# Rebalancing GpSimd and Vector work across the expert pipeline, the middle block and layer-0 attention

A Trainium2 kernel in raw Bass, reviewed for correctness before it was run.

## The reference

~~~python
import numpy as np
import jax
import jax.numpy as jnp
def _softmax(x, axis=-1):
    return jax.nn.softmax(x, axis=axis)
def _gelu(x):
    return jax.nn.gelu(x, approximate=True)
def _silu(x):
    return jax.nn.silu(x)
def _sigmoid(x):
    return jax.nn.sigmoid(x)
def _layernorm(x, axis=-1, eps=1e-05):
    m = jnp.mean(x, axis=axis, keepdims=True)
    v = jnp.var(x, axis=axis, keepdims=True)
    return (x - m) / jnp.sqrt(v + eps)
def _scatter_add(tgt, idx, src, axis=0):
    return tgt.at[idx].add(src)
def _segment_sum(src, seg, n):
    return jax.ops.segment_sum(src, seg, n)
kernel_name = 'mk_recurrent_d2_jaxref_r8_bce96d'
def setup_inputs(seed: int=0):
    np.random.seed(seed)
    _w = jnp.asarray
    def _L0_attn_setup():
        import jax, jax.numpy as jnp
        import numpy as np
        D_MODEL = 128
        N_HEADS = 16
        D_HEAD = D_MODEL // N_HEADS
        RPE_HIDDEN = 32
        def _rpe_bias(T, w1, b1, w2, b2):
            pos = jnp.arange(T, dtype=jnp.float32)
            rel = pos[:, None] - pos[None, :]
            rel = jnp.sign(rel) * jnp.log1p(jnp.abs(rel))
            h = jax.nn.relu(rel[..., None] * w1[0] + b1)
            bias = h @ w2 + b2
            return jnp.transpose(bias, (2, 0, 1))
        key = jax.random.key(seed)
        ks = jax.random.split(key, 8)
        B, T = (2, 256)
        s = lambda fan_in: 1.0 / np.sqrt(fan_in)
        return {'x': jax.random.normal(ks[0], (B, T, D_MODEL), dtype=jnp.float32), 'w_qkv': jax.random.uniform(ks[1], (D_MODEL, 3 * D_MODEL), jnp.float32, -s(D_MODEL), s(D_MODEL)), 'b_qkv': jnp.zeros((3 * D_MODEL,), jnp.float32), 'w_out': jax.random.uniform(ks[2], (D_MODEL, D_MODEL), jnp.float32, -s(D_MODEL), s(D_MODEL)), 'b_out': jnp.zeros((D_MODEL,), jnp.float32), 'w1_rpe': jax.random.uniform(ks[3], (1, RPE_HIDDEN), jnp.float32, -1.0, 1.0), 'b1_rpe': jax.random.uniform(ks[4], (RPE_HIDDEN,), jnp.float32, -1.0, 1.0), 'w2_rpe': jax.random.uniform(ks[5], (RPE_HIDDEN, N_HEADS), jnp.float32, -s(RPE_HIDDEN), s(RPE_HIDDEN)), 'b2_rpe': jnp.zeros((N_HEADS,), jnp.float32)}
    _L0_attn_in = _L0_attn_setup()
    def _L0_ffn_setup():
        import jax, jax.numpy as jnp
        import numpy as np
        ALPHA = 1.702
        LIMIT = 7.0
        TOP_K = 2
        key = jax.random.key(seed)
        ks = jax.random.split(key, 4)
        B, S, H, E, I = (2, 128, 128, 8, 256)
        return {'hidden_states': jax.random.normal(ks[0], (B, S, H), jnp.float32), 'router_weight': jax.random.normal(ks[1], (E, H), jnp.float32), 'router_bias': jnp.zeros((E,), jnp.float32), 'gate_up_proj': jax.random.normal(ks[2], (E, H, 2 * I), jnp.float32) * 0.02, 'gate_up_bias': jnp.zeros((E, 2 * I), jnp.float32), 'down_proj': jax.random.normal(ks[3], (E, I, H), jnp.float32) * 0.02, 'down_bias': jnp.zeros((E, H), jnp.float32)}
    _L0_ffn_in = _L0_ffn_setup()
    def _L1_attn_setup():
        import jax, jax.numpy as jnp
        import numpy as np
        B, S, D, H = (2, 256, 128, 16)
        HD = D // H
        key = jax.random.key(seed)
        ks = jax.random.split(key, 5)
        x = jax.random.normal(ks[0], (B, S, D), dtype=jnp.float32)
        qk_w = jax.random.normal(ks[1], (D, 2 * D), dtype=jnp.float32) * 0.02
        qk_b = jnp.zeros((2 * D,), dtype=jnp.float32)
        v_w = jax.random.normal(ks[2], (D, D), dtype=jnp.float32) * 0.02
        cproj_w = jax.random.normal(ks[3], (D, D), dtype=jnp.float32) * 0.02
        resid_gain = jnp.ones((1, H, 1, 1), dtype=jnp.float32)
        skip_gain = jnp.ones((1, H, 1, 1), dtype=jnp.float32)
        centre_gain = jnp.ones((1, H, 1, 1), dtype=jnp.float32)
        return {'x': x, 'qk_w': qk_w, 'qk_b': qk_b, 'v_w': v_w, 'cproj_w': cproj_w, 'resid_gain': resid_gain, 'skip_gain': skip_gain, 'centre_gain': centre_gain}
    _L1_attn_in = _L1_attn_setup()
    def _L1_ffn_setup():
        import jax, jax.numpy as jnp
        import numpy as np
        key = jax.random.key(seed)
        k1, k2, k3, k4, k5 = jax.random.split(key, 5)
        d_in, d_out, r = (128, 128, 32)
        x = jax.random.normal(k1, (8, 1024, d_in), dtype=jnp.float32)
        W = jax.random.normal(k2, (d_out, d_in), dtype=jnp.float32) * (1.0 / np.sqrt(d_in))
        b = jax.random.normal(k3, (d_out,), dtype=jnp.float32) * 0.01
        V_r = jax.random.normal(k4, (d_in, r), dtype=jnp.float32) * (1.0 / np.sqrt(d_in))
        C = jax.random.normal(k5, (d_out, r), dtype=jnp.float32) * (1.0 / np.sqrt(r))
        return {'x': x, 'W': W, 'b': b, 'V_r': V_r, 'C': C}
    _L1_ffn_in = _L1_ffn_setup()
    _d = {'L0_attn_x': _L0_attn_in['x'], 'L0_attn_w_qkv': _L0_attn_in['w_qkv'], 'L0_attn_b_qkv': _L0_attn_in['b_qkv'], 'L0_attn_w_out': _L0_attn_in['w_out'], 'L0_attn_b_out': _L0_attn_in['b_out'], 'L0_attn_w1_rpe': _L0_attn_in['w1_rpe'], 'L0_attn_b1_rpe': _L0_attn_in['b1_rpe'], 'L0_attn_w2_rpe': _L0_attn_in['w2_rpe'], 'L0_attn_b2_rpe': _L0_attn_in['b2_rpe'], 'L0_ffn_router_weight': _L0_ffn_in['router_weight'], 'L0_ffn_router_bias': _L0_ffn_in['router_bias'], 'L0_ffn_gate_up_proj': _L0_ffn_in['gate_up_proj'], 'L0_ffn_gate_up_bias': _L0_ffn_in['gate_up_bias'], 'L0_ffn_down_proj': _L0_ffn_in['down_proj'], 'L0_ffn_down_bias': _L0_ffn_in['down_bias'], 'L1_attn_qk_w': _L1_attn_in['qk_w'], 'L1_attn_qk_b': _L1_attn_in['qk_b'], 'L1_attn_v_w': _L1_attn_in['v_w'], 'L1_attn_cproj_w': _L1_attn_in['cproj_w'], 'L1_attn_resid_gain': _L1_attn_in['resid_gain'], 'L1_attn_skip_gain': _L1_attn_in['skip_gain'], 'L1_attn_centre_gain': _L1_attn_in['centre_gain'], 'L1_ffn_W': _L1_ffn_in['W'], 'L1_ffn_b': _L1_ffn_in['b'], 'L1_ffn_V_r': _L1_ffn_in['V_r'], 'L1_ffn_C': _L1_ffn_in['C']}
    _x0 = _d['L0_attn_x']
    _d['L0_attn_x'] = jax.random.normal(jax.random.fold_in(jax.random.key(seed), 1), (16, 256, 128), dtype=_x0.dtype)
    del _x0
    return _d
def reference(L0_attn_x, L0_attn_w_qkv, L0_attn_b_qkv, L0_attn_w_out, L0_attn_b_out, L0_attn_w1_rpe, L0_attn_b1_rpe, L0_attn_w2_rpe, L0_attn_b2_rpe, L0_ffn_router_weight, L0_ffn_router_bias, L0_ffn_gate_up_proj, L0_ffn_gate_up_bias, L0_ffn_down_proj, L0_ffn_down_bias, L1_attn_qk_w, L1_attn_qk_b, L1_attn_v_w, L1_attn_cproj_w, L1_attn_resid_gain, L1_attn_skip_gain, L1_attn_centre_gain, L1_ffn_W, L1_ffn_b, L1_ffn_V_r, L1_ffn_C):
    def _L0_attn_ref(x, w_qkv, b_qkv, w_out, b_out, w1_rpe, b1_rpe, w2_rpe, b2_rpe):
        import jax, jax.numpy as jnp
        import numpy as np
        D_MODEL = 128
        N_HEADS = 16
        D_HEAD = D_MODEL // N_HEADS
        RPE_HIDDEN = 32
        def _rpe_bias(T, w1, b1, w2, b2):
            pos = jnp.arange(T, dtype=jnp.float32)
            rel = pos[:, None] - pos[None, :]
            rel = jnp.sign(rel) * jnp.log1p(jnp.abs(rel))
            h = jax.nn.relu(rel[..., None] * w1[0] + b1)
            bias = h @ w2 + b2
            return jnp.transpose(bias, (2, 0, 1))
        B, T, C = x.shape
        qkv = x @ w_qkv + b_qkv
        q, k, v = jnp.split(qkv, 3, axis=-1)
        def heads(t):
            return jnp.transpose(t.reshape(B, T, N_HEADS, D_HEAD), (0, 2, 1, 3))
        q, k, v = (heads(q), heads(k), heads(v))
        scores = jnp.einsum('bhtd,bhsd->bhts', q, k) / np.sqrt(D_HEAD)
        scores = scores + _rpe_bias(T, w1_rpe, b1_rpe, w2_rpe, b2_rpe)[None]
        attn = jax.nn.softmax(scores, axis=-1)
        out = jnp.einsum('bhts,bhsd->bhtd', attn, v)
        out = jnp.transpose(out, (0, 2, 1, 3)).reshape(B, T, C)
        return out @ w_out + b_out
    def _L0_ffn_ref(hidden_states, router_weight, router_bias, gate_up_proj, gate_up_bias, down_proj, down_bias):
        import jax, jax.numpy as jnp
        import numpy as np
        ALPHA = 1.702
        LIMIT = 7.0
        TOP_K = 2
        B, S, H = hidden_states.shape
        E, _, two_I = gate_up_proj.shape
        I = two_I // 2
        flat = hidden_states.reshape(B * S, H)
        logits = flat @ router_weight.T + router_bias
        scores = jax.nn.softmax(logits, axis=-1)
        topk_w, topk_idx = jax.lax.top_k(scores, TOP_K)
        gu = jnp.einsum('th,ehn->ten', flat, gate_up_proj) + gate_up_bias
        gate = jnp.minimum(gu[..., :I], LIMIT)
        up = jnp.clip(gu[..., I:], -LIMIT, LIMIT)
        glu = gate * jax.nn.sigmoid(gate * ALPHA)
        act = (up + 1.0) * glu
        down = jnp.einsum('tei,eih->teh', act, down_proj) + down_bias
        gathered = jnp.take_along_axis(down, topk_idx[:, :, None], axis=1)
        out = (gathered * topk_w[:, :, None]).sum(axis=1)
        return out.reshape(B, S, H)
    def _L1_attn_ref(x, qk_w, qk_b, v_w, cproj_w, resid_gain, skip_gain, centre_gain):
        import jax, jax.numpy as jnp
        import numpy as np
        B, S, D, H = (2, 256, 128, 16)
        HD = D // H
        b, s, d = x.shape
        h, hd = (H, d // H)
        qk = x @ qk_w + qk_b
        q, k = jnp.split(qk, 2, axis=-1)
        v = x @ v_w
        q = q.reshape(b, s, h, hd).transpose(0, 2, 1, 3)
        k = k.reshape(b, s, h, hd).transpose(0, 2, 1, 3)
        v = v.reshape(b, s, h, hd).transpose(0, 2, 1, 3)
        scores = jnp.einsum('bhqd,bhkd->bhqk', q, k) / jnp.sqrt(jnp.float32(hd))
        causal = jnp.tril(jnp.ones((s, s), dtype=bool))
        neg = jnp.finfo(scores.dtype).min
        scores = jnp.where(causal, scores, neg)
        attn = jax.nn.softmax(scores, axis=-1)
        row = jnp.arange(1, s + 1, dtype=jnp.float32)
        uniform = jnp.tril(jnp.ones((s, s), dtype=jnp.float32) / row[:, None])
        eye = jnp.eye(s, dtype=jnp.float32)
        new_attn = resid_gain * attn + skip_gain * eye[None, None] - centre_gain * uniform[None, None]
        out = jnp.einsum('bhqk,bhkd->bhqd', new_attn, v)
        out = out.transpose(0, 2, 1, 3).reshape(b, s, d)
        out = out @ cproj_w
        return out
    def _L1_ffn_ref(x, W, b, V_r, C):
        import jax, jax.numpy as jnp
        import numpy as np
        base = jnp.einsum('bsd,od->bso', x, W) + b
        correction = jnp.einsum('bsr,or->bso', jnp.einsum('bsd,dr->bsr', x, V_r), C)
        return base + correction
    x = L0_attn_x
    xn = _layernorm(x, axis=-1)
    s = _L0_attn_ref(xn, L0_attn_w_qkv, L0_attn_b_qkv, L0_attn_w_out, L0_attn_b_out, L0_attn_w1_rpe, L0_attn_b1_rpe, L0_attn_w2_rpe, L0_attn_b2_rpe)
    g = _silu(_L0_ffn_ref(xn, L0_ffn_router_weight, L0_ffn_router_bias, L0_ffn_gate_up_proj, L0_ffn_gate_up_bias, L0_ffn_down_proj, L0_ffn_down_bias))
    x = x + s * g
    xn = _layernorm(x, axis=-1)
    s = _L1_attn_ref(xn, L1_attn_qk_w, L1_attn_qk_b, L1_attn_v_w, L1_attn_cproj_w, L1_attn_resid_gain, L1_attn_skip_gain, L1_attn_centre_gain)
    g = _silu(_L1_ffn_ref(xn, L1_ffn_W, L1_ffn_b, L1_ffn_V_r, L1_ffn_C))
    x = x + s * g
    return x
_drawn_inputs = setup_inputs
def setup_inputs(seed=0):
    import zlib
    import numpy as np
    out = dict(_drawn_inputs(seed))
    spreads = {'L0_attn_b_qkv': (0.0, 0.8),
     'L0_attn_b_out': (0.0, 0.8),
     'L0_attn_b2_rpe': (0.0, 2.0),
     'L0_ffn_router_bias': (0.0, 0.8),
     'L0_ffn_gate_up_bias': (0.0, 0.8),
     'L0_ffn_down_bias': (0.0, 0.8),
     'L1_attn_qk_b': (0.0, 2.0),
     'L1_attn_resid_gain': (1.0, 0.6),
     'L1_attn_skip_gain': (1.0, 0.6),
     'L1_attn_centre_gain': (1.0, 0.6)}
    factors = {'L0_attn_w_qkv': 8.0,
     'L0_attn_w_out': 8.0,
     'L0_attn_w1_rpe': 8.0,
     'L0_attn_b1_rpe': 8.0,
     'L0_attn_w2_rpe': 8.0,
     'L0_ffn_router_weight': 8.0,
     'L0_ffn_gate_up_proj': 8.0,
     'L0_ffn_down_proj': 8.0,
     'L1_attn_qk_w': 64.0,
     'L1_ffn_b': 200.0,
     'L1_attn_v_w': 8.0,
     'L1_attn_cproj_w': 8.0,
     'L1_ffn_W': 8.0,
     'L1_ffn_V_r': 8.0,
     'L1_ffn_C': 8.0}
    for name, (base, spread) in spreads.items():
        noise = np.random.default_rng([zlib.crc32(name.encode()), seed]).standard_normal(out[name].shape)
        drawn = base * np.exp(spread * noise) if base else spread * noise
        out[name] = jnp.asarray(drawn.astype(out[name].dtype))
    for name, factor in factors.items():
        out[name] = (out[name] * factor).astype(out[name].dtype)
    return out
~~~

## The kernel before

This version passed the check below.

Parts that the change does not touch are left out, as marked.

~~~python
from contextlib import ExitStack
import concourse.bass as bass
from concourse import mybir
ALU = mybir.AluOpType
ACT = mybir.ActivationFunctionType
F32 = mybir.dt.float32
BF16 = mybir.dt.bfloat16
U32 = mybir.dt.uint32
I32 = mybir.dt.int32
AX = mybir.AxisListType
P = 128
B, T, D = 16, 256, 128
H, HD = 16, 8
Q4 = 4
NT = B * T // P
E, I = 8, 256
TOPK = 2
G = 8
SLOT_TILES = NT * TOPK + E
FLIGHT = 8
SPARE = FLIGHT * P
RPE = 32
RANK = 32
ALPHA, LIMIT = 1.702, 7.0
EPS = 1e-5
QSCALE = float(HD) ** -0.5
NEG = -1.0e30
PARTS = 3
PAIRS = 6
QROWS = PAIRS * HD
REL = 512
TAB = 384
C_EYE, C_MA, C_MB = 0, P, 2 * P
C_UT = 3 * P
C_RANK = C_UT + T + P
C_FLIP = C_RANK + E
C_BEFORE = C_FLIP + 128
C_TILES = C_BEFORE + 128
C_ROWS = C_TILES + NT + SLOT_TILES
C_SPARE = C_ROWS + NT
C_ALL = C_SPARE + FLIGHT
W_LOADS, R_LOADS = 20, 5
PAIR_OF_ONES = float.fromhex("0x1.007f00p+0")
# ... lines 44 to 56 left out
def build(nc, x_in, w_qkv, b_qkv, w_out, b_out, w1_rpe, b1_rpe, w2_rpe, b2_rpe, router_w, router_b,
          gu_w, gu_b, down_w, down_b, qk_w, qk_b, v_w, cproj_w, resid, skip, centre, f_w, f_b, f_v, f_c,
          consts, rel, out):
    with ExitStack() as ctx:
        def sb(name, shape, dt=F32):
            return ctx.enter_context(nc.sbuf_tensor(name, shape, dt))
        def sem(name):
            return ctx.enter_context(nc.semaphore(name))
# ... lines 65 to 71 left out
        v.ps = ctx.enter_context(nc.psum_tensor("ps", [P, 8, 512], F32))
# ... lines 73 to 126 left out
        v.bias_f = nc.dram_tensor("bias_f", (H, REL), F32, kind="Internal")
        v.bias_r = nc.dram_tensor("bias_r", (H, REL), BF16, kind="Internal")
        v.parts_d = nc.dram_tensor("parts_d", (3, 2, PARTS, P, T), BF16, kind="Internal")
        v.bias3_d = nc.dram_tensor("bias3_d", (PARTS, 5 * E, P), BF16, kind="Internal")
        v.slots_in = nc.dram_tensor("slots_in", (SLOT_TILES * P, D + 2), F32, kind="Internal")
        v.mixed = nc.dram_tensor("mixed", (SPARE + TOPK * B * T, D), F32, kind="Internal")
        v.max_d = nc.dram_tensor("max_d", (3, PARTS, 2, H, P), BF16, kind="Internal")
# ... lines 134 to 138 left out
def setup(nc, v):
# ... lines 140 to 165 left out
    NB = H * TAB // 512
# ... lines 167 to 188 left out
    with nc.Block() as block:
        def routing(dve):
# ... lines 191 to 211 left out
            pick(L2, m2, one2)
            nc.vector.tensor_tensor(both, one1, one2, ALU.add).then_inc(chosen, 1)
            nc.vector.tensor_tensor(ew, L, wide(m1), ALU.subtract).then_inc(gaps, 1)
            nc.vector.tensor_tensor(gap, m2, m1, ALU.subtract).then_inc(gaps, 1)
# ... lines 216 to 246 left out
        def _(sp):
# ... lines 248 to 293 left out
            sp.dma_start(v.slots_in[:, :].rearrange("(t p) d -> p t d", p=P),
                         zero.unsqueeze(1).broadcast_to([P, SLOT_TILES, D + 2])).then_inc(cleared, 16)
            sp.wait_ge(cleared, 16)
        @block.gpsimd
        def _(pool):
            nc.gpsimd.memset(v.zrow[:], 0.0).then_inc(zeroed, 1)
            for buf in range(3):
                nc.gpsimd.memset(v.qs[:, buf].bitcast(F32), 0.0).then_inc(zeroed, 1)
                nc.gpsimd.memset(v.ks[:, buf].bitcast(F32), 0.0).then_inc(zeroed, 1)
            nc.gpsimd.memset(v.vpad[:], 0.0).then_inc(zeroed, 1)
            nc.gpsimd.memset(v.onespad[:], 0.0).then_inc(zeroed, 1)
            pool.wait_ge(zeroed, 9)
            for i in range(4):
                nc.gpsimd.memset(v.onespad[:, i, 8 * i:8 * i + 8], 1.0).then_inc(zeroed, 1)
            pool.wait_ge(zeroed, 13)
            nc.gpsimd.memset(v.ks[32:64].rearrange("p b h t -> p (b h t)").bitcast(F32), PAIR_OF_ONES).then_inc(zeroed, 1)
        @block.vector
        def _(dve):
# ... lines 312 to 315 left out
            dve.wait_ge(r_load, 16 * R_LOADS)
            nc.vector.tensor_scalar(hid[0:RPE, :], relb, rpc[:, 0:1], rpc[:, 1:2], ALU.mult, ALU.add).then_inc(hidden, 1)
            dve.wait_ge(hidden, 1)
            nc.vector.tensor_scalar(hid[0:RPE, :], hid[0:RPE, :], 0.0, None, ALU.max).then_inc(hidden, 1)
# ... lines 320 to 344 left out
            nc.vector.tensor_tensor(v.wvs[:].rearrange("p (h d) -> p h d", d=HD), vw,
                                    gains[:, 1, :].unsqueeze(2).broadcast_to([P, H, HD]), ALU.mult).then_inc(copied, 1)
            nc.vector.scalar_tensor_tensor(v.wv1[:, 1, :].rearrange("p (h d) -> p h d", d=HD), vw, -1.0,
                                           gains[:, 2, :].unsqueeze(2).broadcast_to([P, H, HD]),
                                           ALU.mult, ALU.mult).then_inc(copied, 1)
            dve.wait_ge(eb_load, 32)
            for c in range(PARTS):
# ... lines 352 to 357 left out
            nc.vector.tensor_copy(v.rwT[:], ps[:, 2, 8:8 + E]).then_inc(small_cp, 1)
            nc.vector.tensor_scalar(v.cols[:, 0:1], ps[:, 2, 0:1], QSCALE, None, ALU.mult).then_inc(small_cp, 1)
            nc.vector.tensor_copy(v.cols[:, 1:3], ps[:, 2, 1:3]).then_inc(small_cp, 1)
            nc.vector.tensor_scalar(v.cols[:, 3:4], ps[:, 2, 3:4], QSCALE, None, ALU.mult).then_inc(small_cp, 1)
            nc.vector.tensor_copy(v.cols[:, 4:6], ps[:, 2, 4:6]).then_inc(small_cp, 1)
            nc.vector.tensor_copy(fvT, ps[0:RANK, 2, 128:256]).then_inc(small_cp, 1)
# ... lines 364 to 436 left out
def layernorm_vector(nc, dve, v, ln, sq, rs, x_load=None):
    for half in range(2):
# ... lines 439 to 442 left out
        if x_load is not None:
            dve.wait_ge(x_load, 16 * (half + 1))
        nc.vector.tensor_reduce(s, xh, AX.X, ALU.add).then_inc(ln, 1)
        dve.wait_ge(ln, n + 1)
        nc.vector.tensor_scalar(m, s, 1.0 / D, None, ALU.mult).then_inc(ln, 1)
        dve.wait_ge(ln, n + 2)
        nc.vector.tensor_tensor(gh, xh, m.unsqueeze(2).broadcast_to([P, 16, D]), ALU.subtract).then_inc(ln, 1)
        dve.wait_ge(sq, half + 1)
        nc.vector.tensor_reduce(var, v.squares, AX.X, ALU.add).then_inc(ln, 1)
        dve.wait_ge(rs, half + 1)
        nc.vector.reciprocal(r, r).then_inc(ln, 1)
        dve.wait_ge(ln, n + 5)
        nc.vector.tensor_tensor(gh, gh, r.unsqueeze(2).broadcast_to([P, 16, D]), ALU.mult).then_inc(ln, 1)
def layernorm_scalar(nc, act, v, ln, sq, rs):
    for half in range(2):
# ... lines 458 to 461 left out
        nc.scalar.activation(v.stat[:, 2, a], v.stat[:, 1, a], ACT.Sqrt, bias=v.eps[:, 0:1], scale=1.0 / D).then_inc(rs, 1)
def pipeline(eng, body, first, loop, rounds, last, period, count):
    for k in range(first, loop):
        body(Step(k, 0, period, count))
# ... lines 466 to 470 left out
def experts(nc, v):
# ... lines 472 to 496 left out
    dn_full, y_evac = sem("ex_dn_full"), sem("ex_y_evac")
    def run(eng, body):
        pipeline(eng, body, -1, 7, 8, SLOT_TILES + 3, FLIGHT, SLOT_TILES)
    with nc.Block() as block:
        @block.sync
        def _(sp):
            def body(s):
                if s.has(1):
                    b = s.buf(1)
                    if s.has(-7):
                        turn = 16 * (s.turn(-7) + 1)
                        sp.wait_ge(y_store[b], turn if isinstance(turn, int) else sp.snap(sp.to_reg(turn)))
                    sp.dma_start(xg[:, b, :], v.slots_in[bass.ds(s.n(1) * P, P), :]).then_inc(x_load[b], 16)
            run(sp, body)
        @block.tensor
        def _(pe):
            def expert(s, d):
                return nc.tensor.value_load(v.owner[0:1, bass.ds(s.n(d), 1)], min_val=0, max_val=E - 1)
            def body(s):
                if s.has(1):
                    b = s.buf(1)
# ... lines 518 to 521 left out
                if s.has(-2):
                    b = s.buf(-2) % 2
                    pe.wait_ge(a_done, s.n(-2) + 1)
                    if s.has(-4):
                        pe.wait_ge(a_evac, s.n(-4) + 1)
                    for c in range(2):
                        mm = nc.tensor.transpose(ps[:, 4 + b, P * c:P * c + P], ac[:, b, P * c:P * c + P], eye)
                    mm.then_inc(a_full, 1)
                if s.has():
                    b = s.buf() % 2
# ... lines 532 to 535 left out
                    if s.has(-2):
                        pe.wait_ge(clipped, 2 * (s.n(-2) + 1))
                    nc.tensor.matmul(ps[:, b, :], xgT[:, b, :], wgu[:, bass.ds(e, 1), :].rearrange("p a n -> p (a n)"),
                                     start=True, stop=False)
                    nc.tensor.matmul(ps[:, b, :], onesb, gub[:, bass.ds(e, 1), :].rearrange("p a n -> p (a n)"),
                                     start=False, stop=True).then_inc(gu_full, 1)
                if s.has(-3):
# ... lines 543 to 551 left out
                    nc.tensor.matmul(o, onesb, dnb[:, bass.ds(e, 1), :].rearrange("p a n -> p (a n)"),
                                     start=False, stop=True).then_inc(dn_full, 1)
            run(pe, body)
        @block.scalar
        def _(act):
            def body(s):
                if s.has(1):
                    b = s.buf(1) % 2
                    act.wait_ge(x_full, s.n(1) + 1)
                    if s.has(-1):
                        act.wait_ge(gu_full, s.n(-1) + 1)
                    nc.scalar.activation(xgT[:, b, :], ps[:, 2 + b, 0:P], ACT.Copy).then_inc(x_evac, 1)
                if s.has(-2):
                    b = s.buf(-2) % 2
                    act.wait_ge(a_full, s.n(-2) + 1)
                    if s.has(-4):
                        act.wait_ge(dn_full, s.n(-4) + 1)
                    nc.scalar.activation(acT[:, b, :], ps[:, 4 + b, 0:I], ACT.Copy).then_inc(a_evac, 1)
                if s.has():
                    b = s.buf() % 2
                    act.wait_ge(clipped, 2 * s.n() + 1)
                    if s.has(-2):
                        act.wait_ge(glu, s.n(-2) + 1)
                    nc.scalar.activation(sg[:, b, :], gt[:, b, :], ACT.Sigmoid, scale=ALPHA).then_inc(sig, 1)
            run(act, body)
        @block.vector
        def _(dve):
            nc.vector.memset(onesb, 1.0).then_inc(ones_set, 1)
            def body(s):
                if s.has(-1):
                    b = s.buf(-1) % 2
                    dve.wait_ge(glu, s.n(-1) + 1)
                    dve.wait_ge(clipped, 2 * (s.n(-1) + 1))
                    if s.has(-3):
                        dve.wait_ge(a_full, s.n(-3) + 1)
                    nc.vector.scalar_tensor_tensor(ac[:, b, :], up[:, b, :], 1.0, gl[:, b, :], ALU.add, ALU.mult
                                                   ).then_inc(a_done, 1)
                if s.has():
                    b = s.buf() % 2
                    dve.wait_ge(gu_full, s.n() + 1)
                    if s.has(-2):
                        dve.wait_ge(glu, s.n(-2) + 1)
                        dve.wait_ge(a_done, s.n(-2) + 1)
                    nc.vector.tensor_scalar(gt[:, b, :], ps[:, b, 0:I], LIMIT, None, ALU.min).then_inc(clipped, 1)
                    nc.vector.tensor_scalar(up[:, b, :], ps[:, b, I:2 * I], LIMIT, -LIMIT, ALU.min, ALU.max
                                            ).then_inc(clipped, 1)
                if s.has(-3):
                    dve.wait_ge(dn_full, s.n(-3) + 1)
                    if s.has(-7):
                        dve.wait_ge(y_store[s.buf(-7)], 16 * (s.turn(-7) + 1))
                    b = s.buf(-3)
                    nc.vector.tensor_tensor(rows[:, b:b + 1], xg[:, b, D:D + 1], cst[:, C_SPARE + b:C_SPARE + b + 1], ALU.max
                                            ).then_inc(y_evac, 1)
                    nc.vector.tensor_scalar(yo[:, b % 4, :], ps[:, 6 + b % 2, 0:D], xg[:, b, D + 1:D + 2], None, ALU.mult
                                            ).then_inc(y_evac, 1)
            run(dve, body)
        @block.gpsimd
        def _(pool):
            def body(s):
                if s.has(-4):
                    pool.wait_ge(y_evac, 2 * (s.n(-4) + 1))
                if s.has():
                    b = s.buf() % 2
                    pool.wait_ge(sig, s.n() + 1)
                    if s.has(-2):
                        pool.wait_ge(a_done, s.n(-2) + 1)
                    nc.gpsimd.tensor_tensor(gl[:, b, :], gt[:, b, :], sg[:, b, :], ALU.mult).then_inc(glu, 1)
                if s.has(-4):
                    b = s.buf(-4)
                    nc.gpsimd.indirect_dma_start(v.mixed[:, :], bass.IndirectOffsetOnAxis(ap=rows[:, b:b + 1], axis=0),
                                                 yo[:, b % 4, :], None).then_inc(y_store[b], 16)
            run(pool, body)
            for b in range(FLIGHT):
                pool.wait_ge(y_store[b], 16 * (SLOT_TILES // FLIGHT))
def middle(nc, v):
    sem = v.sem
# ... lines 628 to 633 left out
    got = [sem(f"mi_loaded{i}") for i in range(4)]
    cleared = sem("mi_stacks_cleared")
    mix, s1 = sem("mi_mix"), sem("mi_sigmoid")
    scaled = sem("mi_scaled")
    res, var, nrm = sem("mi_residual"), sem("mi_variance"), sem("mi_normalise")
    sqd, sqt = sem("mi_squares"), sem("mi_sqrt")
    tr, trc, fm, s2, gd = sem("mi_tr"), sem("mi_trc"), sem("mi_ffn"), sem("mi_ffn_sigmoid"), sem("mi_gate")
    eps_set = sem("mi_eps")
    def tiles(a, g):
        return a[:, 4 * g:4 * g + 4, :]
    def four(a):
        return a.rearrange("p (t d) -> p t d", d=D)
    with nc.Block() as block:
        @block.sync
        def _(sp):
            for g in range(G):
                if g >= 4:
                    sp.wait_ge(res, 4 * (g - 4) + 1)
                for k in range(TOPK):
                    first = SPARE + B * T * k + 4 * P * g
                    sp.dma_start(four(ys[:, g % 4, k]),
                                 v.mixed[first:first + 4 * P, :].rearrange("(c p) d -> p c d", p=P)).then_inc(got[g % 4], 16)
        @block.gpsimd
        def _(pool):
            for g in range(G + 1):
                if g < G:
                    y, z = ys[:, g % 4, 0], ys[:, g % 4, 1]
                    pool.wait_ge(got[g % 4], 32 * (g // 4 + 1))
                    nc.gpsimd.tensor_tensor(y, y, z, ALU.add).then_inc(mix, 1)
                    pool.wait_ge(mix, 2 * g + 1)
                    nc.gpsimd.tensor_tensor(four(z), four(y), tiles(gate, g), ALU.mult).then_inc(mix, 1)
                if g >= 1:
                    z = ys[:, (g - 1) % 4, 1]
                    pool.wait_ge(s1, g)
                    pool.wait_ge(mix, 2 * g)
                    nc.gpsimd.tensor_tensor(z, z, sgm[:, (g - 1) % 2], ALU.mult).then_inc(scaled, 1)
            nc.gpsimd.memset(v.qs[:, 1:3].bitcast(F32), 0.0).then_inc(cleared, 1)
            nc.gpsimd.memset(v.ks[:, 1].bitcast(F32), 0.0).then_inc(cleared, 1)
            pool.wait_ge(cleared, 2)
            nc.gpsimd.memset(v.ks[32:64, 1].bitcast(F32), PAIR_OF_ONES).then_inc(cleared, 1)
        @block.vector
        def _(dve):
            nc.vector.memset(v.eps[:], EPS).then_inc(eps_set, 1)
            def residual(g):
                n = 4 * g
                dve.wait_ge(scaled, g + 1)
                nc.vector.tensor_tensor(tiles(x, g), tiles(x, g), four(ys[:, g % 4, 1]), ALU.add).then_inc(res, 1)
                dve.wait_ge(res, n + 1)
                nc.vector.tensor_reduce(stat[:, 0, 4 * g:4 * g + 4], tiles(x, g), AX.X, ALU.add).then_inc(res, 1)
                dve.wait_ge(res, n + 2)
                nc.vector.tensor_scalar(stat[:, 3, 4 * g:4 * g + 4], stat[:, 0, 4 * g:4 * g + 4], 1.0 / D, None, ALU.mult
                                        ).then_inc(res, 1)
                dve.wait_ge(res, n + 3)
                nc.vector.tensor_tensor(tiles(gate, g), tiles(x, g),
                                        stat[:, 3, 4 * g:4 * g + 4].unsqueeze(2).broadcast_to([P, 4, D]), ALU.subtract
                                        ).then_inc(res, 1)
            def variance(g):
                dve.wait_ge(sqd, g + 1)
                nc.vector.tensor_reduce(stat[:, 1, 4 * g:4 * g + 4], four(sqr[:, g % 2]), AX.X, ALU.add).then_inc(var, 1)
            def normalise(g):
                r = stat[:, 2, 4 * g:4 * g + 4]
                dve.wait_ge(sqt, g + 1)
                nc.vector.reciprocal(r, r).then_inc(nrm, 1)
                dve.wait_ge(nrm, 2 * g + 1)
                nc.vector.tensor_tensor(tiles(gate, g), tiles(gate, g), r.unsqueeze(2).broadcast_to([P, 4, D]), ALU.mult
                                        ).then_inc(nrm, 1)
            def silu(g):
                dve.wait_ge(s2, g + 1)
                nc.vector.tensor_tensor(tiles(gate, g), four(ps[:, 4 + g % 4, :]), tiles(gate, g), ALU.mult).then_inc(gd, 1)
            for g in range(G + 3):
                for stage, lag in ((residual, 0), (normalise, 2), (variance, 1), (silu, 3)):
# ... lines 705 to 707 left out
        def _(act):
            def mixture_sigmoid(g):
                act.wait_ge(mix, 2 * g + 1)
                if g >= 2:
                    act.wait_ge(scaled, g - 1)
                nc.scalar.activation(sgm[:, g % 2], ys[:, g % 4, 0], ACT.Sigmoid).then_inc(s1, 1)
            def square(g):
# ... lines 715 to 752 left out
class Units:
# ... lines 754 to 759 left out
    def exists(self, k, kind):
        return 0 <= (k if kind == "A" else k - 1) < B
    def slot(self, k, pos):
        return (len(self.order) * k + pos) % 3
    def before(self, k, pos):
        n = len(self.order) * k + pos - 3
        while n >= 0:
            kk, p = divmod(n, len(self.order))
# ... lines 768 to 772 left out
def attention(nc, v, layer):
    U = Units(8 if layer == 0 else 6)
    NU = U.count
    ps, x, gate, xnT, probs, qs, ks = v.ps, v.x, v.gate, v.xnT, v.probs, v.qs, v.ks
    cst, vpad, onespad, cols, xb, vcen = v.cst, v.vpad, v.onespad, v.cols, v.xb, v.vcen
    qkf, qkr, qk3, mx, mres, m3, mT = v.qkf, v.qkr, v.qk3, v.mx, v.mres, v.m3, v.mT
    rden, on, yt, eyeb, maskA, maskB = v.rden, v.on, v.yt, v.eyeb, v.maskA, v.maskB
    wqk, wo = (v.wqk0, v.wo0) if layer == 0 else (v.wqk1, v.wo1)
    bq, bk = (0, 1) if layer == 0 else (3, 4)
    ring = ps[:, 0:6, :].rearrange("p (s b) n -> p s (b n)", s=3)
    od = ps[:, 6, :]
    misc = ps[:, 7, :]
    def sem(name):
        return v.sem(f"l{layer}_{name}")
    full = {"A": sem("a_full"), "B": sem("b_full")}
    used = {"A": sem("a_used"), "B": sem("b_used")}
    exp_done = sem("exp_done") if layer == 0 else used["B"]
    pv_done = sem("pv_done")
    qk_full, v_full = sem("qk_full"), sem("v_full")
    y_full, mt_full = sem("y_full"), sem("mt_full")
    qk_evac, v_evac = sem("qk_evac"), sem("v_evac")
    y_evac, mt_evac = sem("y_evac"), sem("mt_evac")
    s1_done, r1_done, s2_done, s3_done = sem("s1"), sem("r1"), sem("s2"), sem("s3")
    xb_done = sem("xb")
    max_parts = sem("max_parts")
    rd_done, on_done = sem("rd"), sem("on")
    part_st = [sem(f"part_st{i}") for i in range(3)]
    stack_ld = [sem(f"stack_ld{i}") for i in range(3)]
    max_st = [sem(f"max_st{i}") for i in range(3)]
    max_ld = [sem(f"max_ld{i}") for i in range(3)]
    if layer == 0:
        sorted_in = sem("sorted_in")
        labelled = sem("labelled")
    else:
        e_full, e_evac = sem("e_full"), sem("e_evac")
        fin_done = sem("fin")
        out_st = [sem(f"out_st{i}") for i in range(3)]
    STACK_DMAS = 10
    MISC = ["QK", "V", "E", "Y", "M"] if layer else ["QK", "V", "Y", "M"]
    LAG = {"QK": 1, "V": 0, "E": -2, "Y": -2, "M": 0}
    EVAC = {"QK": qk_evac, "V": v_evac, "Y": y_evac, "M": mt_evac}
    if layer:
        EVAC["E"] = e_evac
    COUNT = {"QK": 2, "V": 3 if layer else 2, "E": 1, "Y": 1, "M": 1}
    def misc_free(eng, s, use):
        at = MISC.index(use)
        for back in range(0, -3, -1):
            for m in reversed(MISC[:at] if back == 0 else MISC):
                if s.has(back + LAG[m]):
                    eng.wait_ge(EVAC[m], COUNT[m] * (s.n(back + LAG[m]) + 1))
                    return
    def heads_of(kind, j):
        if layer == 0:
            return range(4 * (j // 2), 4 * (j // 2) + 4), j % 2, T
        if j < 4:
            return range(4 * j, 4 * j + 4), (1 if kind == "A" else 0), T
        return range(8 * (j - 4), 8 * (j - 4) + 8), (0 if kind == "A" else 1), P
    def emit(eng, body):
        pipeline(eng, body, -1, 3, 4, B + 1, 3, B)
    with nc.Block() as block:
        @block.sync
        def _(sp):
            def ahead(*counts):
                return [c if isinstance(c, int) else sp.snap(sp.to_reg(c)) for c in counts]
            def stacks(s):
                b = s.buf(1)
                made, stored, scored = ahead(s.n(1) + 1, 16 * (s.turn(1) + 1), NU * (s.n(-2) + 1))
                sp.wait_ge(s3_done, made)
                sp.dma_start(v.parts_d[b].rearrange("a c p t -> p a c t"), qk3[:]).then_inc(part_st[b], 16)
                sp.wait_ge(part_st[b], stored)
                if s.has(-2):
                    sp.wait_ge(full["B"], scored)
                part = v.parts_d[b].rearrange("a c (d h) t -> a (c d) h t", d=HD)
                for row, n in ((0, 3), (3, 2), (5, 1)):
                    sp.dma_start(qs[8 * row:8 * (row + n), b], part[0, 0:8 * n]).then_inc(stack_ld[b], 16)
                for row, c in enumerate((0, 0, 0, 1, 1, 2)):
                    sp.dma_start(ks[8 * row:8 * row + 8, b], part[1, 8 * c:8 * c + 8]).then_inc(stack_ld[b], 16)
                sp.dma_start(qs[QROWS:QROWS + PARTS, b], v.zrow[:].unsqueeze(1).broadcast_to([PARTS, H, T])
                             ).then_inc(stack_ld[b], 16)
            def maxima(s):
# ... lines 853 to 858 left out
                for t in range(2):
                    sp.dma_start(qs[QROWS:QROWS + PARTS, b, :, P * t:P * t + P], v.max_d[b, :, t]
                                 ).then_inc(max_ld[b], 16)
            def body(s):
                if s.has(1):
                    stacks(s)
                if s.has():
                    maxima(s)
            emit(sp, body)
            if layer == 0:
                sp.wait_ge(full["B"], NU * (B - 1))
                sp.dma_start(v.wgu, v.gu_w.rearrange("e h n -> h e n")).then_inc(v.w_load, 16)
# ... lines 871 to 875 left out
            for b in range(3):
                uses = len(range(b, B, 3))
                sp.wait_ge(max_ld[b], 32 * uses)
                if layer:
                    sp.wait_ge(out_st[b], 16 * uses)
        def rest_one(eng, ops, s):
            eng.wait_ge(s1_done, s.n(1) + 1)
            ops.tensor_tensor(qkr[:], qkf[:], qk3[:, :, 0, :], ALU.subtract).then_inc(r1_done, 1)
        def rest_two(eng, ops, s):
            eng.wait_ge(s2_done, s.n(1) + 1)
            ops.tensor_tensor(qk3[:, :, 2, :], qkr[:], qk3[:, :, 1, :], ALU.subtract).then_inc(s3_done, 1)
        @block.gpsimd
        def _(pool):
            if layer == 0:
                for k in range(TOPK):
                    if k:
                        pool.wait_ge(sorted_in, 16 * NT)
                    nc.gpsimd.tensor_copy(v.rows[:, :, D:D + 1], v.rowid[:, k].unsqueeze(2)).then_inc(labelled, 1)
                    nc.gpsimd.tensor_copy(v.rows[:, :, D + 1:D + 2], v.wt[:, k].unsqueeze(2)).then_inc(labelled, 1)
                    pool.wait_ge(labelled, 2 * (k + 1))
                    for t in range(NT):
                        nc.gpsimd.indirect_dma_start(v.slots_in[:, :],
                                                     bass.IndirectOffsetOnAxis(ap=v.place[:, k, t:t + 1], axis=0),
                                                     v.rows[:, t, :], None).then_inc(sorted_in, 16)
                pool.wait_ge(sorted_in, 16 * TOPK * NT)
            else:
                def body(s):
                    if s.has(1):
                        rest_one(pool, nc.gpsimd, s)
                        rest_two(pool, nc.gpsimd, s)
                emit(pool, body)
        @block.vector
        def _(dve):
            def maximum(s, j, slot):
                heads, t, w = heads_of("A", j)
                dve.wait_ge(full["A"], NU * s.n() + j + 1)
                nc.vector.tensor_reduce(mx[:, s.buf(), t, heads[0]:heads[-1] + 1],
                                        ring[:, slot].rearrange("p (h n) -> p h n", n=w), AX.X, ALU.max
                                        ).then_inc(used["A"], 1)
            def add_bias(s, j, slot):
                heads, c, _ = heads_of("B", j)
                off = P * (1 - c)
                dve.wait_ge(full["B"], NU * s.n(-1) + j + 1)
                if s.has(-2):
                    dve.wait_ge(pv_done, NU * s.n(-2) + j + 1)
                nc.vector.tensor_tensor(probs[:, j, :].rearrange("p (h n) -> p h n", n=T),
                                        ring[:, slot].rearrange("p (h n) -> p h n", n=T),
                                        v.tabB[:, heads[0]:heads[0] + 4, off:off + T], ALU.add).then_inc(used["B"], 1)
            def divide(s):
                b = s.buf(-2)
                dve.wait_ge(pv_done, NU * (s.n(-2) + 1))
                nc.vector.reciprocal(rden[:], od[:, T:2 * T]).then_inc(rd_done, 1)
                dve.wait_ge(rd_done, s.n(-2) + 1)
                if s.has(-3):
                    dve.wait_ge(y_full, s.n(-3) + 1)
                if layer == 0:
                    nc.vector.tensor_tensor(on[:], od[:, 0:T], rden[:], ALU.mult).then_inc(on_done, 1)
                else:
                    nc.vector.scalar_tensor_tensor(on[:], od[:, 0:T], cols[:, 5:6], rden[:], ALU.mult, ALU.mult
                                                   ).then_inc(on_done, 1)
            def add_shape(s):
                b = s.buf(-2)
                dve.wait_ge(e_full, s.n(-2) + 1)
                dve.wait_ge(on_done, s.n(-2) + 1)
                nc.vector.tensor_tensor(on[:], misc[:, 0:T], on[:], ALU.add).then_inc(e_evac, 1)
            def maximum_parts(s):
                m = mx[:, s.buf()]
                n = 4 * s.n()
                dve.wait_ge(used["A"], NU * (s.n() + 1))
                if s.has(-1):
                    dve.wait_ge(mt_full, s.n(-1) + 1)
                nc.vector.tensor_scalar(m3[:, 0], m, -1.0, None, ALU.mult).then_inc(max_parts, 1)
                dve.wait_ge(max_parts, n + 1)
                nc.vector.scalar_tensor_tensor(mres[:], m, -1.0, m3[:, 0], ALU.mult, ALU.subtract).then_inc(max_parts, 1)
                dve.wait_ge(max_parts, n + 2)
                nc.vector.tensor_copy(m3[:, 1], mres[:]).then_inc(max_parts, 1)
                dve.wait_ge(max_parts, n + 3)
                nc.vector.tensor_tensor(m3[:, 2], mres[:], m3[:, 1], ALU.subtract).then_inc(max_parts, 1)
            def project(s):
# ... lines 955 to 957 left out
                g = gate[:, bass.ds(s.n(-2) * 2, 2), :]
                if layer == 0:
                    if s.k == 2:
                        dve.wait_ge(sorted_in, 16 * TOPK * NT)
                    nc.vector.tensor_tensor(g, o, v.bo[:].unsqueeze(1).broadcast_to([P, 2, D]), ALU.add).then_inc(y_evac, 1)
                else:
                    xt = x[:, bass.ds(s.n(-2) * 2, 2), :]
                    if s.has(-3):
                        dve.wait_ge(out_st[s.buf(-3)], 16 * (s.turn(-3) + 1))
                    nc.vector.tensor_tensor(y, o, g, ALU.mult).then_inc(y_evac, 1)
                    dve.wait_ge(y_evac, s.n(-2) + 1)
                    nc.vector.tensor_tensor(y, xt, y, ALU.add).then_inc(fin_done, 1)
            def body(s):
                if s.has(-2):
                    divide(s)
                for pos, (kind, j) in enumerate(U.order):
                    if U.exists(s.k, kind):
                        (maximum if kind == "A" else add_bias if layer == 0 else lambda *a: None)(s, j, U.slot(s.k, pos))
                    if kind == "A" and j == NU - 1 and s.has():
                        maximum_parts(s)
                    if layer and pos == 4 and s.has(-2):
                        add_shape(s)
                    if layer == 0 and s.has(1):
                        if pos == 1:
                            rest_one(dve, nc.vector, s)
                        if pos == 4:
                            rest_two(dve, nc.vector, s)
                    if pos == 7 and s.has(-2):
                        project(s)
                if layer == 0 and s.k == B:
                    dve.wait_ge(full["A"], NU * B)
                    nc.vector.memset(v.biases.bitcast(F32), 0.0).then_inc(v.b_zero, 1)
            emit(dve, body)
        @block.scalar
        def _(act):
            def parts_one(s):
                b = s.buf(1)
                act.wait_ge(qk_full, s.n(1) + 1)
                if s.has():
                    act.wait_ge(s3_done, s.n() + 1)
                nc.scalar.activation(qkf[:, 0], misc[:, 0:T], ACT.Identity, bias=cols[:, bq:bq + 1], scale=QSCALE
                                     ).then_inc(qk_evac, 1)
                nc.scalar.activation(qkf[:, 1], misc[:, T:2 * T], ACT.Identity, bias=cols[:, bk:bk + 1]
                                     ).then_inc(qk_evac, 1)
                act.wait_ge(qk_evac, 2 * (s.n(1) + 1))
                if s.has():
                    act.wait_ge(part_st[s.buf()], 16 * (s.turn() + 1))
# ... lines 1005 to 1008 left out
            def values(s):
                b = s.buf()
                act.wait_ge(v_full, s.n() + 1)
                if s.has(-3):
                    act.wait_ge(pv_done, NU * (s.n(-3) + 1))
                w = P if layer == 0 else 2 * P
                pv = misc[:, 0:2 * w].rearrange("p (c a n) -> p c a n", c=2, n=P)
                dst = vpad[:, b].rearrange("p c (i w) -> p c i w", w=40)
                for c in range(2):
                    nc.scalar.activation(dst[:, 4 * c:4 * c + 4, :, 0:HD],
                                               pv[:, c, 0, :].rearrange("p (q i d) -> p q i d", q=4, i=4), ACT.Copy
                                         ).then_inc(v_evac, 1)
                if layer:
                    if s.has(-3):
                        act.wait_ge(e_full, s.n(-3) + 1)
# ... lines 1024 to 1039 left out
            def store(s):
                b = s.buf(-2)
                act.wait_ge(fin_done, s.n(-2) + 1)
                act.dma_start(v.out[bass.ds(s.n(-2), 1)].rearrange("b (c p) d -> p (b c) d", p=P),
                             yt[:].rearrange("p (c d) -> p c d", c=2)).then_inc(out_st[b], 16)
            def body(s):
                if s.has():
                    if s.has(-1):
# ... lines 1048 to 1064 left out
        def _(pe):
            def batch_tokens(s, d):
                return xnT[:, bass.ds(s.n(d) * T, T)]
            def slot_free(s, pos):
                former = U.before(s.k, pos)
                if former:
                    kind, j, back = former
                    pe.wait_ge(used[kind], NU * s.n(back - (kind == "B")) + j + 1)
            def first_pass(s, pos, j):
                b, o = s.buf(), ring[:, U.slot(s.k, pos)]
                heads, t, w = heads_of("A", j)
# ... lines 1076 to 1078 left out
                for n, h in enumerate(heads):
# ... lines 1080 to 1096 left out
                    if last:
                        mm.then_inc(full["A"], 1)
            def second_pass(s, pos, j):
                b, o = s.buf(-1), ring[:, U.slot(s.k, pos)]
                heads, c, w = heads_of("B", j)
# ... lines 1102 to 1119 left out
            def values(s, d, j):
# ... lines 1121 to 1135 left out
                mm.then_inc(pv_done, 1)
            def body(s):
                if s.has(-2):
                    values(s, -2, NU - 2)
# ... lines 1140 to 1182 left out
_INS = ['L0_attn_x', 'L0_attn_w_qkv', 'L0_attn_b_qkv', 'L0_attn_w_out', 'L0_attn_b_out', 'L0_attn_w1_rpe',
# ... lines 1184 to 1209 left out
def kernel(**inputs):
# ... lines 1211 to 1218 left out
    for name, a in given.items():
        a = _np.ascontiguousarray(a)
        arrays[f"in_{name}_dram"] = a
        args.append(nc.dram_tensor(f"in_{name}_dram", a.shape, _mybir.dt.from_np(a.dtype), kind="ExternalInput").ap())
    shape = inputs["L0_attn_x"].shape
    args.append(nc.dram_tensor("out_0_dram", shape, _mybir.dt.float32, kind="ExternalOutput").ap())
# ... lines 1225 to 1228 left out
~~~

## The change

The change takes work off the Vector engine's critical path and fills idle GpSimd time. In the experts, Vector clips the current tile's gate and up values before it multiplies the previous tile, so the sigmoid can start sooner. In the middle block, the clearing of the attention stacks is spread over the group loop instead of trailing it. In layer-0 attention, GpSimd takes over the two split-remainder subtractions from step 3 on, once its scatters are done, while Vector keeps those of the prologue.

~~~diff
--- before.py
+++ after.py
@@ -577,16 +577,8 @@
         @block.vector
         def _(dve):
             nc.vector.memset(onesb, 1.0).then_inc(ones_set, 1)
             def body(s):
-                if s.has(-1):
-                    b = s.buf(-1) % 2
-                    dve.wait_ge(glu, s.n(-1) + 1)
-                    dve.wait_ge(clipped, 2 * (s.n(-1) + 1))
-                    if s.has(-3):
-                        dve.wait_ge(a_full, s.n(-3) + 1)
-                    nc.vector.scalar_tensor_tensor(ac[:, b, :], up[:, b, :], 1.0, gl[:, b, :], ALU.add, ALU.mult
-                                                   ).then_inc(a_done, 1)
                 if s.has():
                     b = s.buf() % 2
                     dve.wait_ge(gu_full, s.n() + 1)
                     if s.has(-2):
@@ -594,8 +586,16 @@
                         dve.wait_ge(a_done, s.n(-2) + 1)
                     nc.vector.tensor_scalar(gt[:, b, :], ps[:, b, 0:I], LIMIT, None, ALU.min).then_inc(clipped, 1)
                     nc.vector.tensor_scalar(up[:, b, :], ps[:, b, I:2 * I], LIMIT, -LIMIT, ALU.min, ALU.max
                                             ).then_inc(clipped, 1)
+                if s.has(-1):
+                    b = s.buf(-1) % 2
+                    dve.wait_ge(glu, s.n(-1) + 1)
+                    dve.wait_ge(clipped, 2 * (s.n(-1) + 1))
+                    if s.has(-3):
+                        dve.wait_ge(a_full, s.n(-3) + 1)
+                    nc.vector.scalar_tensor_tensor(ac[:, b, :], up[:, b, :], 1.0, gl[:, b, :], ALU.add, ALU.mult
+                                                   ).then_inc(a_done, 1)
                 if s.has(-3):
                     dve.wait_ge(dn_full, s.n(-3) + 1)
                     if s.has(-7):
                         dve.wait_ge(y_store[s.buf(-7)], 16 * (s.turn(-7) + 1))
@@ -655,8 +655,12 @@
                                  v.mixed[first:first + 4 * P, :].rearrange("(c p) d -> p c d", p=P)).then_inc(got[g % 4], 16)
         @block.gpsimd
         def _(pool):
             for g in range(G + 1):
+                if g in (2, 3):
+                    nc.gpsimd.memset(v.qs[:, g - 1].bitcast(F32), 0.0).then_inc(cleared, 1)
+                if g == 4:
+                    nc.gpsimd.memset(v.ks[:, 1].bitcast(F32), 0.0).then_inc(cleared, 1)
                 if g < G:
                     y, z = ys[:, g % 4, 0], ys[:, g % 4, 1]
                     pool.wait_ge(got[g % 4], 32 * (g // 4 + 1))
                     nc.gpsimd.tensor_tensor(y, y, z, ALU.add).then_inc(mix, 1)
@@ -666,11 +670,10 @@
                     z = ys[:, (g - 1) % 4, 1]
                     pool.wait_ge(s1, g)
                     pool.wait_ge(mix, 2 * g)
                     nc.gpsimd.tensor_tensor(z, z, sgm[:, (g - 1) % 2], ALU.mult).then_inc(scaled, 1)
-            nc.gpsimd.memset(v.qs[:, 1:3].bitcast(F32), 0.0).then_inc(cleared, 1)
-            nc.gpsimd.memset(v.ks[:, 1].bitcast(F32), 0.0).then_inc(cleared, 1)
-            pool.wait_ge(cleared, 2)
+            pool.wait_ge(cleared, 3)
+            pool.wait_ge(scaled, G)
             nc.gpsimd.memset(v.ks[32:64, 1].bitcast(F32), PAIR_OF_ONES).then_inc(cleared, 1)
         @block.vector
         def _(dve):
             nc.vector.memset(v.eps[:], EPS).then_inc(eps_set, 1)
@@ -807,8 +810,9 @@
         e_full, e_evac = sem("e_full"), sem("e_evac")
         fin_done = sem("fin")
         out_st = [sem(f"out_st{i}") for i in range(3)]
     STACK_DMAS = 10
+    LOOP = 3
     MISC = ["QK", "V", "E", "Y", "M"] if layer else ["QK", "V", "Y", "M"]
     LAG = {"QK": 1, "V": 0, "E": -2, "Y": -2, "M": 0}
     EVAC = {"QK": qk_evac, "V": v_evac, "Y": y_evac, "M": mt_evac}
     if layer:
@@ -827,9 +831,9 @@
         if j < 4:
             return range(4 * j, 4 * j + 4), (1 if kind == "A" else 0), T
         return range(8 * (j - 4), 8 * (j - 4) + 8), (0 if kind == "A" else 1), P
     def emit(eng, body):
-        pipeline(eng, body, -1, 3, 4, B + 1, 3, B)
+        pipeline(eng, body, -1, LOOP, 4, B + 1, 3, B)
     with nc.Block() as block:
         @block.sync
         def _(sp):
             def ahead(*counts):
@@ -897,14 +901,13 @@
                         nc.gpsimd.indirect_dma_start(v.slots_in[:, :],
                                                      bass.IndirectOffsetOnAxis(ap=v.place[:, k, t:t + 1], axis=0),
                                                      v.rows[:, t, :], None).then_inc(sorted_in, 16)
                 pool.wait_ge(sorted_in, 16 * TOPK * NT)
-            else:
-                def body(s):
-                    if s.has(1):
-                        rest_one(pool, nc.gpsimd, s)
-                        rest_two(pool, nc.gpsimd, s)
-                emit(pool, body)
+            def body(s):
+                if s.has(1) and (layer or s.k >= LOOP):
+                    rest_one(pool, nc.gpsimd, s)
+                    rest_two(pool, nc.gpsimd, s)
+            emit(pool, body)
         @block.vector
         def _(dve):
             def maximum(s, j, slot):
                 heads, t, w = heads_of("A", j)
@@ -977,11 +980,11 @@
                         maximum_parts(s)
                     if layer and pos == 4 and s.has(-2):
                         add_shape(s)
                     if layer == 0 and s.has(1):
-                        if pos == 1:
+                        if pos == 1 and s.k < LOOP:
                             rest_one(dve, nc.vector, s)
-                        if pos == 4:
+                        if pos == 4 and s.k < LOOP:
                             rest_two(dve, nc.vector, s)
                     if pos == 7 and s.has(-2):
                         project(s)
                 if layer == 0 and s.k == B:
~~~

## The check

The check is the build for the chip, then a run in the instruction-level simulator with its race detector on. The run must end, and the outputs must be finite and agree with the reference within bounds. The ways it can end:

A. it passes
B. a data race: two accesses to the same memory (SBUF, PSUM or DRAM) that nothing orders, a PSUM bank conflict among them
C. a semaphore race: a wait that different increments can meet, or an increment or clear that is not ordered with a wait and can change what the wait sees
D. deadlock or hang: instructions wait on each other for ever, whether the build finds the cycle, the simulator stops, or the run times out
E. NaN or inf turns up in an output or on the way
F. wrong values: finite, but they differ from the reference by more than the check allows
G. a read of memory that was never written or still holds another tile's data, or an access out of bounds
H. the build refuses the kernel: no space, an operand or instruction that the hardware rules do not allow, or a check of the builder such as low-precision accumulation
I. the chip stops the program with an error

## The review, before the run

**Layer-0 remainders, the largest change.** `emit` runs k = -1..2 as prologue, 12 looped steps (3..14), then the tail up to 17.
- Vector keeps `s.k < LOOP`, which is n(1) = 0..3. GpSimd takes `s.k >= LOOP` with `s.has(1)`, which is n(1) = 4..15. That is 4 + 12 = 16 batches, none twice and none missing.
- `U.slot(s.k, pos)` and `s.k == B` already need `s.k` to be a Python integer on this scale, so the split is static.

`r1_done` and `s3_done` now have two incrementing engines.
- At k = 3 ScalarE's `parts_one` waits `act.wait_ge(s3_done, s.n() + 1)`, i.e. 4, which is Vector's last increment. It also waits on `part_st` of batch 3 before the copy that follows.
- GpSimd's first `rest_one` waits for `s1_done` 5, which is raised after those waits. GpSimd's increments 5.. therefore come after Vector's 1..4.
- Sync's wait for `s3_done` 4 precedes the `part_st` completion, so it is ordered too. No count can be met by either engine.

The same chain orders the data.
- `qkr` is rewritten only after Vector's `rest_two` of batch 3.
- `qk3[:, :, 2]` is rewritten only after batch 3's store has landed.
- `rest_two` waits for `s2_done`, which ScalarE raises after it consumes `qkr`. The read of `qkr` on the same engine is therefore fenced.

Hang: GpSimd reaches the loop after `wait_ge(sorted_in, 16 * TOPK * NT)` = 1024. The 64 scatters need only `labelled` and their own semaphore. Vector's wait for the same count at k = 2 needs nothing from GpSimd's loop. No cycle.

Operands and numerics: layer 1 already runs these two subtractions on GpSimd with the same tensors and dtypes.

Late overlays: the `v.wgu` load and the `v.biases` memset follow `full` counts that depend on the stacks of the last batches. Those counts follow `s3_done`.

**Experts.** Vector's step n is now clip(n), product(n-1), output(n-3).
- clip(n) overwrites `gt` and `up` of tile n-2. It waits for `glu` n-1 and `a_done` n-1. `glu` follows `sig`, so both readers of `gt` are finished. product(n-2) ran in Vector's step n-1.
- product(n-1) waits for `clipped` 2n, `glu` n and, through `a_full`, the transpose of tile n-3. These are the right counts although clip(n) may already have raised `clipped` to 2n+2. All `clipped` increments come from one in-order engine.
- PSUM: banks 0/1 are refilled only after `clipped` 2(n-1). Banks 2/3, 4/5 and 6/7 keep their guards.
- Cycle: gu(n) on TensorE follows the transpose of n-2, which needs product(n-2) in Vector's step n-1. That product needs `glu` n-1, and gu(n-1) must already have let clip(n-1) pass. Every dependency points to an earlier step, or to an earlier point of the same step. The first product is at k = 1, after clip(1) and clip(0).

**Middle.** `cleared` rises at g = 2, 3 and 4, and `wait_ge(cleared, 3)` matches. The ones memset over `ks[32:64, 1]` follows the zeroing by a semaphore. The Trainium skill's "GPSIMD Engine Reference" requires this only when a core reads what another wrote, so it is more than enough. `scaled` reaches G = 8, so that wait is met.

The place that deserves the least trust is aliasing, because the backing of `ys`, `sgm` and `sqr` is not shown.
- In the earlier version the trailing memsets were unordered against Vector's last `residual` and `variance`. A clean run of that version means `ys` and `sqr` cannot lie in `qs[:, 1:3]` or `ks[:, 1]`.
- `sgm` is left out of that argument. Nothing visible places it in the stacks.
- The cleared regions appear to hold expert weights, which are dead after the expert block's end.

**Build.** The memset views match those in `setup`, and no space or semaphores are added.

Chances: A 91, B 3, C 2, D 1.5, E 0.5, F 1, G 0.5, H 0.4, I 0.1.

Forecast: A

## The result

The version passed the check.

## An earlier try

An earlier version of this change failed with a data race:

~~~text
RaceCondition: Serialization hazard (Pool instruction with Q7 core 2 writing SBUF partitions 32-47 then Pool instruction with Q7 core 0 writing SBUF partitions 32-47): the earlier instruction is Pool instruction #275 and engine Pool is only synchronized with Pool instructions through #273 when the current instruction issues; two Q7 cores both reading, or both writing, the same 16 SBUF partitions at the same time can corrupt data and hang the Pool engine (seen on trn2 hardware). Make the Pool engine wait for the earlier instruction's completion before it issues the current one.
Earlier instruction:
I-5391 :  PL TensorTensor wait:S[mi_mix]>=8 out=[dt.float32@probs_set+3584:[[8192, 128], [1, 512]]] in=[dt.float32@probs_set+3584:[[8192, 128], [1, 512]], dt.float32@probs_set+4608:[[8192, 128], [1, 512]]] op=AluOpType.mult  update:S[mi_scaled]++1
Current instruction:
I-5393 :  PL Memset wait:S[mi_stacks_cleared]>=3 out=[dt.float32@ks_set+198656:[[6144, 32], [1, 2048]]] mode=Const constant=1065369472  update:S[mi_stacks_cleared]++1
~~~

From that version to this one:

~~~diff
--- before.py
+++ after.py
@@ -654,32 +654,32 @@
                     sp.dma_start(four(ys[:, g % 4, k]),
                                  v.mixed[first:first + 4 * P, :].rearrange("(c p) d -> p c d", p=P)).then_inc(got[g % 4], 16)
         @block.gpsimd
         def _(pool):
             for g in range(G + 1):
                 if g in (2, 3):
                     nc.gpsimd.memset(v.qs[:, g - 1].bitcast(F32), 0.0).then_inc(cleared, 1)
                 if g == 4:
                     nc.gpsimd.memset(v.ks[:, 1].bitcast(F32), 0.0).then_inc(cleared, 1)
-                if g == 5:
-                    pool.wait_ge(cleared, 3)
-                    nc.gpsimd.memset(v.ks[32:64, 1].bitcast(F32), PAIR_OF_ONES).then_inc(cleared, 1)
                 if g < G:
                     y, z = ys[:, g % 4, 0], ys[:, g % 4, 1]
                     pool.wait_ge(got[g % 4], 32 * (g // 4 + 1))
                     nc.gpsimd.tensor_tensor(y, y, z, ALU.add).then_inc(mix, 1)
                     pool.wait_ge(mix, 2 * g + 1)
                     nc.gpsimd.tensor_tensor(four(z), four(y), tiles(gate, g), ALU.mult).then_inc(mix, 1)
                 if g >= 1:
                     z = ys[:, (g - 1) % 4, 1]
                     pool.wait_ge(s1, g)
                     pool.wait_ge(mix, 2 * g)
                     nc.gpsimd.tensor_tensor(z, z, sgm[:, (g - 1) % 2], ALU.mult).then_inc(scaled, 1)
+            pool.wait_ge(cleared, 3)
+            pool.wait_ge(scaled, G)
+            nc.gpsimd.memset(v.ks[32:64, 1].bitcast(F32), PAIR_OF_ONES).then_inc(cleared, 1)
         @block.vector
         def _(dve):
             nc.vector.memset(v.eps[:], EPS).then_inc(eps_set, 1)
             def residual(g):
                 n = 4 * g
                 dve.wait_ge(scaled, g + 1)
                 nc.vector.tensor_tensor(tiles(x, g), tiles(x, g), four(ys[:, g % 4, 1]), ALU.add).then_inc(res, 1)
                 dve.wait_ge(res, n + 1)
                 nc.vector.tensor_reduce(stat[:, 0, 4 * g:4 * g + 4], tiles(x, g), AX.X, ALU.add).then_inc(res, 1)
~~~

## Which parts matter

Each of these was run through the same check:

- the change without its part at lines 581 to 588 (from `if s.has(-1):`) of the kernel before: failed with a data race ("RaceCondition: Single-core race (core 0) / WRITE(probs) without proper synchronization with prior op WRITE(probs) which is DVE instruction #488, but this WRITE is only synchronized with DVE instructions through #487. / Prior Instruction I-4903 : DVE TensorScalarPtr wait:S[ex_clipped]>=2 out=[dt.float32@probs_set+3352:[[8192, 128], [1, 256]]] in=[dt.float32@probs_set+1816:[[8192, 128], [1, 256]], 1, dt.float32@probs_set+2840:[[8192, 128], [1, 256]]] op0=AluOpType.add reverse0=False op1=AluOpType.mult reverse1=False apply_transpose=False is_tensor_scalar_a")
- the change without its part at lines 598 to 598 (from `if s.has(-3):`) of the kernel before: deadlocked ("DeadlockException: Deadlock detected! / simulate(): machine quiescent with 10 timeline(s) still parked — deadlock: /   core 0 I-3562: parked on DeviceAcquire { device: Engine { engine: PE, component: WAIT_STAGE }, role: OTHER, parts: DeviceParts { mask: 65535, mode: 0 } }")
- the change without its part at lines 659 to 672 (from `if g < G:`) of the kernel before: passed the check

## Why

**Ones memset in the middle block.** This is the place an earlier try decides. Before the change the zeroing memsets were the last GpSimd instructions ahead of it. `pool.wait_ge(cleared, 2)` therefore also covered every multiply issued earlier. Moving the memsets up to trips g = 2, 3 and 4 keeps the wait true but shortens its reach.

The earlier try placed `pool.wait_ge(cleared, 3)` and the ones memset at the top of trip 5. The last GpSimd instruction before it is the scaling multiply of trip 4: its wait `mi_mix>=8` is `pool.wait_ge(mix, 2 * g)` with g = 4. The zeroing of `ks` comes ahead of that multiply, so `cleared` said nothing about it. GpSimd was "only synchronized with Pool instructions through #273", and the multiply is #275.

The two instructions share no bytes: one writes `probs_set+3584`, the other `ks_set+198656`. The hazard is that core 2 and core 0 both write partitions 32-47. The core numbers suggest that cores are counted from an instruction's start partition, and `v.ks[32:64, 1]` starts at 32. That reading is inferred from this one message.

The final version issues the memset after the loop, behind `pool.wait_ge(scaled, G)`. The last GpSimd instruction before it is the multiply of trip g = 8, which raises `scaled` to 8 = G. By the checker's "through" counting, that wait covers everything earlier. Adding the wait inside trip 5, or moving the memset without the wait, was not run.

**Where the cleared stacks lie.** The same message places `ys[:, 3, 1]` at `probs_set+3584` and `sgm[:, 1]` at `probs_set+4608`. Neither is in `ks_set`, where the message places `ks`, so zeroing `ks` during the loop does not touch them. The message does not show where `qs` lies; for `qs` the pass has to stand. The run without lines 659 to 672 passed, so the other parts do not need the middle change.

**Expert order.** Vector now clips tile n before it multiplies tile n-1. The two use different halves, because `b` is taken modulo 2. The clip still waits for `glu` and `a_done` of tile n-2, whose product ran one Vector step earlier. Had that wait named tile n-1, Vector would have waited for its own later instruction (not run).

The two half-moves only show that the block has to move as a pair. With both copies, the product of tile 0 in trip 1 (`ex_clipped>=2`) is written again without a wait for the first write, and the race detector stops. With neither, nothing raises `a_done`. TensorE's transposes and, from the third tile, Vector's clip wait for it, and the run deadlocks. Neither run tests the new order itself; the pass of the full version does.

**Layer-0 handover.** Vector handles n(1) = 0..3 and GpSimd 4..15, sixteen batches in all. For batch 4, ScalarE first waits for `s3_done` 4, Vector's last increment, and for the store of batch 3. GpSimd's `rest_one` waits for `s1_done` 5, which comes after both (the line that raises it is among those left out, so this is read from the order of `parts_one`). So the two engines' increments of `r1_done` and `s3_done` do not mix, and `qkr` and `qk3` are free.

An overlap of `s.k` between the two engines would have counted a batch twice, and a gap would have left `s3_done` short (not run). No run leaves this part out, so it rests on the code and the overall pass.

**Not settled.** By the same counting `pool.wait_ge(cleared, 3)` adds nothing beside the `scaled` wait, but no run leaves it out. Nothing shown tells whether the new version is faster.

## On a chip

No chip run is shown. The tool message says that overlapping Q7 cores on the same 16 partitions can corrupt data and hang the GpSimd engine on trn2, and the pass rests on the checker's model of that. The Trainium skill's "SBUF — State Buffer" says that a Vector instruction with two SBUF inputs and a GpSimd instruction that reads SBUF contend for a shared port, the later one waiting, so the gain from moving the subtractions is open as well.

## The review in hindsight

The forecast was right. What decided it was the trip-by-trip counting: 4 + 12 = 16 batches, `s3_done` 4 before increment 5, which is GpSimd's first, and clip(n) against product(n-2). The expert and layer-0 sections stand as written.

There is one real flaw, in the middle section. The review says the ones memset "follows the zeroing by a semaphore" and that this is "more than enough", because the rule concerns a core that reads what another wrote. It then treats `wait_ge(scaled, G)` only as a wait that can be met. The earlier try had the `cleared` wait and failed at this memset. The check also refuses two cores writing the same 16 partitions with nothing ordering them, even in different buffers, so by the checker's counting the `scaled` line is what covers the last multiply (not run without it). The same reasoning would have passed the failing version.

The code held a hint: the old `wait_ge(cleared, 2)` stood behind the last GpSimd instructions, while the new `cleared` increments come from trips 2 to 4 and leave the later multiplies uncovered.

The tool message puts `sgm` in `probs_set`.

## What to carry to other kernels

When an instruction is hoisted, re-read every wait on its semaphore: the wait may have covered other work on the same engine only because that instruction came last. On GpSimd, for a memset over a partition slice, check whether a wait reaches the last GpSimd instruction before it, even if the two write different buffers, because different Q7 cores may serve the same partitions. When a job passes from one engine to another partway through, count the trips on each side and find the wait that puts the first engine's last increment before the second engine's first.
